# A change to a kernel

A Trainium2 kernel in raw Bass. Each change is traced through the code before it is run; then its result is given, and at the end why.

## The inputs

From the reference program:

~~~python
kernel_name = 'mk_dlrm_tower_d1_rec_r8_07d3df'
~~~

The reference program's inputs, by name, type and shape:

~~~text
dense_ctx: float32 [512, 16]
ids: int32 [512, 27]
tbl_0: float32 [1250, 128]
tbl_1: float32 [125000, 128]
tbl_2: float32 [1000, 128]
tbl_3: float32 [1000, 128]
tbl_4: float32 [12500, 128]
tbl_5: float32 [1250, 128]
tbl_6: float32 [1250, 128]
tbl_7: float32 [1250, 128]
tbl_8: float32 [12500, 128]
tbl_9: float32 [1250, 128]
tbl_10: float32 [1250, 128]
tbl_11: float32 [12500, 128]
tbl_12: float32 [1000, 128]
tbl_13: float32 [1250, 128]
tbl_14: float32 [12500, 128]
tbl_15: float32 [12500, 128]
tbl_16: float32 [1000, 128]
tbl_17: float32 [1000, 128]
tbl_18: float32 [12500, 128]
tbl_19: float32 [1000, 128]
tbl_20: float32 [12500, 128]
tbl_21: float32 [12500, 128]
tbl_22: float32 [1250, 128]
tbl_23: float32 [1250, 128]
tbl_24: float32 [1000, 128]
tbl_25: float32 [1000, 128]
tbl_26: float32 [1250, 128]
W_top1: float32 [367, 512]
b_top1: float32 [512]
W_top2: float32 [512, 256]
b_top2: float32 [256]
W_top3: float32 [256, 1]
~~~

## The kernel

This version passes the check below.

~~~python
import concourse.bass as bass
import concourse.mybir as mybir
from contextlib import ExitStack
F32 = mybir.dt.float32
F32R = mybir.dt.float32r
I32 = mybir.dt.int32
I16 = mybir.dt.int16
ALU = mybir.AluOpType
ACT = mybir.ActivationFunctionType
P = 128
BATCH, D, DENSE = 512, 128, 16
H1, H2 = 512, 256
ROWS = [1250, 125000, 1000, 1000, 12500, 1250, 1250, 1250, 12500, 1250, 1250, 12500, 1000, 1250,
        12500, 12500, 1000, 1000, 12500, 1000, 12500, 12500, 1250, 1250, 1000, 1000, 1250]
NF = len(ROWS)
BLOCKS = BATCH // P
TP = P
NS = 12
SMALL = ([f for f in range(NF) if ROWS[f] == 1000] + [f for f in range(NF) if ROWS[f] == 1250])[:NS]
BIG = [f for f in range(NF) if f not in SMALL]
ORDER = BIG + SMALL[-1:] + SMALL[:-1]
NB = len(BIG)
SLOT = [ORDER.index(f) for f in SMALL]
COLS = [slice(0, BATCH)] * (NS - 1) + [slice(P, BATCH)]
WIDTH = [cols.stop - cols.start for cols in COLS]
CHUNKS = [-(-ROWS[f] // TP) for f in SMALL]
MAXCH = max(CHUNKS)
PIECES = [[(0, 2), (2, 4), (4, CHUNKS[t])] if t == 0 else [(0, CHUNKS[t])] for t in range(NS)]
PIECE0 = [sum(len(p) for p in PIECES[:t]) for t in range(NS)]
RUN = 4
RUNS = [[(r, min(r + RUN, b)) for a, b in PIECES[t] for r in range(a, b, RUN)] for t in range(NS)]
RUNS_DONE = [sum(len(runs) for runs in RUNS[:t + 1]) for t in range(NS)]
RUN_OF = [n for n, run in enumerate(run for t in range(NS) for run in RUNS[t]) for _ in range(*run)]
KINDS = sorted(set(CHUNKS))
DONE = [sum(CHUNKS[:t + 1]) for t in range(NS)]
BYACT = [1, 2] * (NS // 2)
ACT_HOTS = [sum(BYACT[:t]) for t in range(NS)]
DVE_HOTS = [sum(CHUNKS[:t]) - ACT_HOTS[t] for t in range(NS)]
LOWAT = 1
RAWS, SPLITS, HOTS, EBANKS = 4, 3, 16, 3
GROUP = 4
GATHERED = [NB + 1] + [NB] * (BLOCKS - 1)
GROUPS = [[list(range(q, min(q + GROUP, GATHERED[c]))) for q in range(0, GATHERED[c], GROUP)]
          for c in range(BLOCKS)]
NG = len(GROUPS[0])
BEFORE = {2: (0, 0), 3: (0, 1), 5: (0, 2), 6: (0, 3), 8: (1, 0), 9: (1, 1), 10: (1, 2), 11: (1, 3)}
EMB_USES = ([use for t in range(NS) for use in ([BEFORE[t]] if t in BEFORE else []) + [t]]
            + [(2, 0), "z0", "z1", (2, 1), (2, 2), (2, 3), (3, 0), (3, 1), "z2", (3, 2), (3, 3), "z3"])
DVE_COPIES = [(2, NG - 1), (3, NG - 1)]
USE = {what: n for n, what in enumerate(EMB_USES)}
BLOCK_USES = [USE[NS - 2] + 1] + [max(USE[c, NG - 1], USE[NS - 1]) + 1 for c in range(1, BLOCKS)]
ND = NF - 1
FOLDS = ND // 2
NPAIR = FOLDS * NF
ZW = NPAIR + DENSE
KCH = [(k, min(P, ZW - k)) for k in range(0, ZW, P)]
LANES = 32
QUADS = P // LANES
GCOLS = LANES // 2 * ND
def pair_rows():
    rows = []
    for k in range(FOLDS):
        for p in range(NF):
            a, b = (p, k + 1) if p <= k else (NF - 1 - p, NF - 1 - k)
            i, j = sorted((ORDER[a], ORDER[b]))
            rows.append(j * (j - 1) // 2 + i)
    return rows + list(range(NPAIR, ZW))
def build(nc, ids, small_ids, small_tables, tables, dense, w1, b1, w2, b2, w3, out):
    ctx = ExitStack()
    with ctx:
        def sb(name, shape, dt=F32):
            return ctx.enter_context(nc.sbuf_tensor(name, shape, dt))
        def ps(name, shape):
            return ctx.enter_context(nc.psum_tensor(name, shape, F32))
        def sem(name):
            return ctx.enter_context(nc.semaphore(name))
        idx = sb("idx", [P, BLOCKS, NF], I32)
        sids = sb("sids", [TP, RAWS, BATCH], I16)
        raw = sb("raw", [TP, RAWS, MAXCH * D])
        hi = sb("hi", [TP, SPLITS, MAXCH * D], F32R)
        lo = sb("lo", [TP, SPLITS, MAXCH * D], F32R)
        hot = sb("hot", [TP, HOTS, BATCH], F32R)
        square = sb("square", [TP, 2, BATCH])
        negrow = sb("negrow", [TP, len(KINDS), MAXCH])
        rowid = sb("rowid", [TP, len(KINDS), MAXCH])
        ident = sb("ident", [P, P])
        upper = sb("upper", [P, FOLDS, NF])
        got = sb("got", [P, BLOCKS, NB + 1, D])
        et = sb("et", [P, BATCH, NF])
        dots = sb("dots", [P, ND, LANES])
        z = sb("z", [P, BLOCKS, ZW])
        zt = sb("zt", [P, len(KCH), P])
        h1t = sb("h1t", [P, H1 // P, P])
        h2t = sb("h2t", [P, H2 // P, P])
        y = sb("y", [P, BLOCKS])
        w1s = sb("w1s", [P, len(KCH), H1])
        w2s = sb("w2s", [P, H1 // P, H2])
        w3s = sb("w3s", [P, H2 // P])
        b1s = sb("b1s", [P, H1 // P])
        b2s = sb("b2s", [P, H2 // P])
        emb = [ps(f"emb{i}", [P, BATCH]) for i in range(EBANKS)]
        gram = ps("gram", [P, 2, 512])
        hid = [ps(f"hid{i}", [P, 2, 256]) for i in range(2)]
        tail = ps("tail", [P, 512])
        hid2 = [tail[:, 0:P], hid[0][:, 0, P:2 * P]]
        def group_views(c, g):
            slots = GROUPS[c][g]
            return (et[:, c * P:(c + 1) * P, slots[0]:slots[-1] + 1],
                    emb[USE[c, g] % EBANKS][:, 0:len(slots) * P].rearrange("p (q b) -> p b q", b=P))
        def uses_copied(engine, uses):
            by_dve = sum(what in DVE_COPIES for what in EMB_USES[:uses])
            zs = sum(isinstance(what, str) for what in EMB_USES[:uses])
            engine.wait_ge(emb_copied, uses - by_dve - zs)
            if by_dve:
                engine.wait_ge(emb_copied_dve, by_dve)
            if zs:
                engine.wait_ge(zt_copied, 2 * zs)
        def z_lines(c):
            return z[:, c, 0:NPAIR].rearrange("p (k i) -> p k i", i=NF)
        idx_in = sem("idx_in")
        table_in = [sem(f"table_in{n}") for n in range(sum(len(p) for p in PIECES))]
        sids_in = [sem(f"sids_in{t}") for t in range(NS)]
        dense_in = sem("dense_in")
        w1_in, w2_in, vec_in = sem("w1_in"), sem("w2_in"), sem("vec_in")
        filled, consts, rows_made = sem("filled"), sem("consts"), sem("rows_made")
        gram_cleared = sem("gram_cleared")
        hi_made, lo_made = sem("hi_made"), sem("lo_made")
        hot_made, act_hot_made, runs_used = sem("hot_made"), sem("act_hot_made"), sem("runs_used")
        squared, warmed = sem("squared"), sem("warmed")
        emb_full, emb_copied, emb_copied_dve = sem("emb_full"), sem("emb_copied"), sem("emb_copied_dve")
        gathered = [[sem(f"gathered{c}_{g}") for g in range(NG)] for c in range(BLOCKS)]
        gram_full, dots_made = sem("gram_full"), sem("dots_made")
        folded, z_made = sem("folded"), sem("z_made")
        zt_full, zt_copied = sem("zt_full"), sem("zt_copied")
        h1_full, h1_made = sem("h1_full"), sem("h1_made")
        h2_full, h2_made, h2_high_made = sem("h2_full"), sem("h2_made"), sem("h2_high_made")
        y_full, y_copied, y_out = sem("y_full"), sem("y_copied"), sem("y_out")
        block = ctx.enter_context(nc.Block())
        @block.sync
        def _(sp):
            sp.dma_start(idx[:, :, :], ids.rearrange("(p c) f -> p c f", c=BLOCKS)).then_inc(idx_in, 16)
            for t in range(NS):
                if t >= RAWS:
                    sp.wait_ge(runs_used, RUNS_DONE[t - RAWS])
                if t:
                    sp.dma_start(sids[:, t % RAWS, :], small_ids[t, :].partition_broadcast(TP)
                                 ).then_inc(sids_in[t], 16)
                for n, (a, b) in enumerate(PIECES[t]):
                    sp.dma_start(raw[:, t % RAWS, a * D:b * D],
                                 small_tables[t][:, a * D:b * D]
                                 ).then_inc(table_in[PIECE0[t] + n], 16)
                if t == RAWS:
                    sp.dma_start(z[:, :, NPAIR:ZW], dense.rearrange("(p c) d -> p c d", c=BLOCKS)).then_inc(dense_in, 16)
                    sp.dma_start(w1s[:, :, :], w1.rearrange("(n p) m -> p n m", p=P)).then_inc(w1_in, 16)
                    sp.dma_start(w2s[:, :, :], w2.rearrange("(k p) m -> p k m", p=P)).then_inc(w2_in, 16)
                    sp.dma_start(w3s[:, :], w3).then_inc(vec_in, 16)
                    sp.dma_start(b1s[:, :], b1).then_inc(vec_in, 16)
                    sp.dma_start(b2s[:, :], b2).then_inc(vec_in, 16)
            sp.wait_ge(y_copied, BLOCKS)
            sp.dma_start(out.rearrange("(p c) o -> p (c o)", c=BLOCKS), y[:, :]).then_inc(y_out, 16)
            sp.wait_ge(y_out, 16)
        @block.gpsimd
        def _(pool):
            for n, ch in enumerate(KINDS):
                nc.gpsimd.iota(rowid[:, n, 0:ch], pattern=[[1, ch]], base=0, channel_multiplier=ch,
                               allow_small_or_imprecise_dtypes=True).then_inc(rows_made, 1)
                nc.gpsimd.iota(negrow[:, n, 0:ch], pattern=[[-1, ch]], base=0, channel_multiplier=-ch,
                               allow_small_or_imprecise_dtypes=True).then_inc(rows_made, 1)
            nc.gpsimd.memset(ident[:, :], 0.0).then_inc(filled, 1)
            nc.gpsimd.memset(upper[:, :, :], 0.0).then_inc(filled, 1)
            pool.wait_ge(filled, 2)
            nc.gpsimd.affine_select(out=ident[:, :], in_=ident[:, :], compare_op=ALU.not_equal, fill=1.0,
                                    base=0, pattern=[[-1, P]], channel_multiplier=1).then_inc(consts, 1)
            nc.gpsimd.affine_select(out=upper[:, :, :], in_=upper[:, :, :], compare_op=ALU.is_ge, fill=1.0,
                                    base=0, pattern=[[1, FOLDS], [-1, NF]], channel_multiplier=0).then_inc(consts, 1)
            pool.wait_ge(idx_in, 16)
            for c in range(BLOCKS):
                for g, slots in enumerate(GROUPS[c]):
                    for q in slots:
                        pool.indirect_dma_start(got[:, c, q, :], None, tables[ORDER[q]][:, :],
                                                bass.IndirectOffsetOnAxis(idx[:, c, ORDER[q]:ORDER[q] + 1], 0)
                                                ).then_inc(gathered[c][g], 16)
        @block.scalar
        def _(act):
            def split_high(t):
                if t >= SPLITS:
                    act.wait_ge(runs_used, RUNS_DONE[t - SPLITS])
                for n, (a, b) in enumerate(PIECES[t]):
                    act.wait_ge(table_in[PIECE0[t] + n], 16)
                    nc.scalar.activation(hi[:, t % SPLITS, a * D:b * D], raw[:, t % RAWS, a * D:b * D],
                                         ACT.Copy).then_inc(hi_made, 1)
            def copy_small(t):
                act.wait_ge(runs_used, RUNS_DONE[t])
                nc.scalar.activation(et[:, COLS[t], SLOT[t]], emb[USE[t] % EBANKS][:, 0:WIDTH[t]], ACT.Copy).then_inc(emb_copied, 1)
            def copy_group(c, g):
                act.wait_ge(emb_full, c * NG + g + 1)
                nc.scalar.activation(*group_views(c, g), ACT.Copy).then_inc(emb_copied, 1)
            def one_hots(t):
                act.wait_ge(sids_in[t], 16)
                for i in range(BYACT[t]):
                    ch, m = CHUNKS[t] - BYACT[t] + i, ACT_HOTS[t] + i
                    if m == 0:
                        act.wait_ge(warmed, 1)
                    if m >= 2:
                        act.wait_ge(act_hot_made, m - 1)
                    nc.scalar.activation(square[:, m % 2, 0:WIDTH[t]], sids[:, t % RAWS, COLS[t]], ACT.Square,
                                         bias=negrow[:, KINDS.index(CHUNKS[t]), ch:ch + 1]
                                         ).then_inc(squared, 1)
                for i in range(BYACT[t]):
                    n, m = DONE[t] - BYACT[t] + i, ACT_HOTS[t] + i
                    act.wait_ge(squared, m + 1)
                    if n >= HOTS:
                        act.wait_ge(runs_used, RUN_OF[n - HOTS] + 1)
                    nc.scalar.activation(hot[:, n % HOTS, 0:WIDTH[t]], square[:, m % 2, 0:WIDTH[t]], ACT.Relu,
                                         bias=1.0, scale=-1.0).then_inc(act_hot_made, 1)
            def fold_first(c):
                act.wait_ge(dots_made, 2 * c + 1)
                nc.scalar.activation(z_lines(c), dots[:, 0:FOLDS, 0:NF], ACT.Copy).then_inc(folded, 1)
            def relu_1(c, half):
                act.wait_ge(h1_full, 2 * c + half + 1)
                for i in range(2):
                    m = 2 * half + i
                    last = nc.scalar.activation(h1t[:, m, :], hid[half][:, i, 0:P], ACT.Relu,
                                                bias=b1s[:, m:m + 1])
                last.then_inc(h1_made, 1)
            def relu_2(c):
                act.wait_ge(h2_full, 2 * c + 1)
                nc.scalar.activation(h2t[:, 0, :], hid2[0], ACT.Relu, bias=b2s[:, 0:1]).then_inc(h2_made, 1)
            act.dma_start(sids[:, 0, :], small_ids[0, :].partition_broadcast(TP)).then_inc(sids_in[0], 16)
            act.wait_ge(rows_made, 2 * len(KINDS))
            nc.scalar.activation(square[:, 0, 0:1], negrow[:, 0, 0:1], ACT.Square).then_inc(warmed, 1)
            split_high(0)
            one_hots(0)
            for t in range(NS):
                if t + 1 < NS:
                    split_high(t + 1)
                    one_hots(t + 1)
                if t in BEFORE:
                    copy_group(*BEFORE[t])
                copy_small(t)
            act.wait_ge(vec_in, 48)
            copy_group(2, 0)
            fold_first(0)
            relu_1(0, 0)
            fold_first(1)
            relu_1(0, 1)
            relu_2(0)
            copy_group(2, 1)
            relu_1(1, 0)
            copy_group(2, 2)
            relu_1(1, 1)
            relu_2(1)
            fold_first(2)
            copy_group(3, 0)
            copy_group(3, 1)
            relu_1(2, 0)
            copy_group(3, 2)
            relu_1(2, 1)
            relu_2(2)
            fold_first(3)
            relu_1(3, 0)
            relu_1(3, 1)
            relu_2(3)
        @block.vector
        def _(dve):
            nc.vector.memset(gram[:, :, :], 0.0).then_inc(gram_cleared, 1)
            dve.wait_ge(rows_made, 2 * len(KINDS))
            for t in range(NS):
                dve.wait_ge(sids_in[t], 16)
                for ch in range(CHUNKS[t] - BYACT[t]):
                    for n, (a, b) in enumerate(PIECES[t]):
                        if ch == a + LOWAT:
                            dve.wait_ge(hi_made, PIECE0[t] + n + 1)
                            nc.vector.tensor_tensor(
                                lo[:, t % SPLITS, a * D:b * D], raw[:, t % RAWS, a * D:b * D],
                                hi[:, t % SPLITS, a * D:b * D].bitcast(F32), ALU.subtract).then_inc(lo_made, 1)
                    n = DONE[t] - CHUNKS[t] + ch
                    if n >= HOTS:
                        dve.wait_ge(runs_used, RUN_OF[n - HOTS] + 1)
                    nc.vector.tensor_scalar(hot[:, n % HOTS, 0:WIDTH[t]], sids[:, t % RAWS, COLS[t]],
                                            rowid[:, KINDS.index(CHUNKS[t]), ch:ch + 1], None,
                                            ALU.is_equal).then_inc(hot_made, 1)
            def relu_2_high(c):
                dve.wait_ge(h2_full, 2 * c + 2)
                nc.vector.tensor_scalar(h2t[:, 1, :], hid2[1], b2s[:, 1:2], 0.0, ALU.add, ALU.max
                                        ).then_inc(h2_high_made, 1)
            def copy_last_group(c):
                dve.wait_ge(emb_full, (c + 1) * NG)
                nc.vector.tensor_copy(*group_views(c, NG - 1)).then_inc(emb_copied_dve, 1)
            def copy_y(c):
                dve.wait_ge(y_full, c + 1)
                nc.vector.tensor_copy(y[:, c:c + 1], tail[:, H2:H2 + 1]).then_inc(y_copied, 1)
            def make_z(c):
                dve.wait_ge(gram_full, c + 1)
                if c:
                    dve.wait_ge(z_made, c)
                    dve.wait_ge(folded, c)
                for a, b in ((0, FOLDS), (FOLDS, ND)):
                    nc.vector.transpose(
                        dots[:, a:b, :].rearrange("p j (h g) -> p j h g", h=2),
                        gram[:, :, 0:GCOLS].rearrange("p h (g j) -> p j h g", j=ND)[:, a:b]
                    ).then_inc(dots_made, 1)
                dve.wait_ge(dots_made, 2 * c + 2)
                dve.wait_ge(folded, c + 1)
                nc.vector.copy_predicated(z_lines(c), upper[:, :, :].bitcast(I32),
                                          dots[:, ND - 1:FOLDS - 1:-1, NF - 1::-1]).then_inc(z_made, 1)
            def copy_zt(c):
                dve.wait_ge(zt_full, c + 1)
                zbank = emb[USE[f"z{c}"] % EBANKS]
                full = len(KCH) - 1
                nc.vector.tensor_copy(zt[:, 0:full, :].rearrange("p n b -> p (n b)"),
                                      zbank[:, 0:full * P]).then_inc(zt_copied, 1)
                nc.vector.tensor_copy(zt[0:KCH[-1][1], full, :],
                                      zbank[0:KCH[-1][1], full * P:(full + 1) * P]).then_inc(zt_copied, 1)
            dve.wait_ge(consts, 2)
            dve.wait_ge(vec_in, 48)
            make_z(0)
            copy_zt(0)
            make_z(1)
            copy_zt(1)
            relu_2_high(0)
            copy_y(0)
            copy_last_group(2)
            relu_2_high(1)
            make_z(2)
            copy_y(1)
            copy_zt(2)
            copy_last_group(3)
            relu_2_high(2)
            make_z(3)
            copy_y(2)
            copy_zt(3)
            relu_2_high(3)
            copy_y(3)
        @block.tensor
        def _(pe):
            def look_up_run(t, run):
                a, b = RUNS[t][run]
                bank = emb[USE[t] % EBANKS][:, 0:WIDTH[t]]
                piece = [n for n, (first, _) in enumerate(PIECES[t]) if first == a]
                if run == 0 and USE[t] >= EBANKS:
                    uses_copied(pe, USE[t] - EBANKS + 1)
                if piece:
                    pe.wait_ge(hi_made, PIECE0[t] + piece[0] + 1)
                for ch in range(a, b):
                    act_ch = ch - (CHUNKS[t] - BYACT[t])
                    if act_ch < 0:
                        pe.wait_ge(hot_made, DVE_HOTS[t] + ch + 1)
                    else:
                        pe.wait_ge(act_hot_made, ACT_HOTS[t] + act_ch + 1)
                    nc.tensor.matmul(bank, hi[:, t % SPLITS, ch * D:(ch + 1) * D],
                                     hot[:, (DONE[t] - CHUNKS[t] + ch) % HOTS, 0:WIDTH[t]],
                                     start=(ch == 0), stop=False)
                if piece:
                    pe.wait_ge(lo_made, PIECE0[t] + piece[0] + 1)
                for ch in range(a, b):
                    last = nc.tensor.matmul(bank, lo[:, t % SPLITS, ch * D:(ch + 1) * D],
                                            hot[:, (DONE[t] - CHUNKS[t] + ch) % HOTS, 0:WIDTH[t]],
                                            start=False, stop=(ch == CHUNKS[t] - 1))
                last.then_inc(runs_used, 1)
            def transpose_group(c, g):
                n = USE[c, g]
                pe.wait_ge(gathered[c][g], 16 * len(GROUPS[c][g]))
                if n >= EBANKS:
                    uses_copied(pe, n - EBANKS + 1)
                for i, q in enumerate(GROUPS[c][g]):
                    last = nc.tensor.transpose(emb[n % EBANKS][:, i * P:(i + 1) * P], got[:, c, q, :],
                                               ident[:, :])
                last.then_inc(emb_full, 1)
            def some_dots(c, quarter):
                if quarter == 0:
                    uses_copied(pe, BLOCK_USES[c])
                    if c:
                        pe.wait_ge(dots_made, 2 * c)
                for g in range(quarter * LANES // 4, (quarter + 1) * LANES // 4):
                    for s in range(QUADS):
                        b = c * P + s * LANES + g
                        last = nc.tensor.matmul(
                            gram[s * LANES:s * LANES + ND, g // 16, g % 16 * ND:(g % 16 + 1) * ND],
                            et[:, b, 0:ND], et[:, b, 1:NF], start=True, stop=True)
                if quarter == 3:
                    last.then_inc(gram_full, 1)
            def transpose_z(c):
                if c == 0:
                    pe.wait_ge(dense_in, 16)
                pe.wait_ge(z_made, c + 1)
                n = USE[f"z{c}"]
                zbank = emb[n % EBANKS]
                uses_copied(pe, n - EBANKS + 1)
                for n, (k, rows) in enumerate(KCH):
                    last = nc.tensor.transpose(zbank[0:rows, n * P:(n + 1) * P], z[:, c, k:k + rows],
                                               ident[:, :])
                last.then_inc(zt_full, 1)
            def layer_1(c, half):
                if c:
                    pe.wait_ge(h1_made, 2 * (c - 1) + half + 1)
                    if half == 0:
                        pe.wait_ge(h2_high_made, c)
                for i in range(2):
                    m = 2 * half + i
                    for n, (k, rows) in enumerate(KCH):
                        if m == 0 and n != 1:
                            pe.wait_ge(zt_copied, 2 * c + (n > 0) + 1)
                        last = nc.tensor.matmul(hid[half][:, i, 0:P], w1s[0:rows, n, m * P:(m + 1) * P],
                                                zt[0:rows, n, :], start=(n == 0), stop=(n == len(KCH) - 1))
                last.then_inc(h1_full, 1)
            def layer_2(c, half):
                if c and half == 0:
                    pe.wait_ge(y_copied, c)
                pe.wait_ge(h1_made, 2 * c + half + 1)
                for m in range(H2 // P):
                    for k in range(2 * half, 2 * half + 2):
                        last = nc.tensor.matmul(hid2[m], w2s[:, k, m * P:(m + 1) * P], h1t[:, k, :],
                                                start=(k == 0), stop=(k == H1 // P - 1))
                    if half == 1:
                        last.then_inc(h2_full, 1)
            def layer_3(c):
                for k in range(H2 // P):
                    pe.wait_ge((h2_made, h2_high_made)[k], c + 1)
                    last = nc.tensor.matmul(tail[:, H2:H2 + 1], h2t[:, k, :], w3s[:, k:k + 1],
                                            start=(k == 0), stop=(k == H2 // P - 1))
                last.then_inc(y_full, 1)
            pe.wait_ge(consts, 2)
            for t in range(NS - 1):
                if t in BEFORE:
                    transpose_group(*BEFORE[t])
                for run in range(len(RUNS[t])):
                    look_up_run(t, run)
            pe.wait_ge(gram_cleared, 1)
            transpose_group(*BEFORE[NS - 1])
            look_up_run(NS - 1, 0)
            some_dots(0, 0)
            look_up_run(NS - 1, 1)
            some_dots(0, 1)
            look_up_run(NS - 1, 2)
            some_dots(0, 2)
            transpose_group(2, 0)
            some_dots(0, 3)
            pe.wait_ge(w1_in, 16)
            pe.wait_ge(w2_in, 16)
            pe.wait_ge(vec_in, 48)
            some_dots(1, 0)
            some_dots(1, 1)
            transpose_z(0)
            some_dots(1, 2)
            layer_1(0, 0)
            some_dots(1, 3)
            layer_1(0, 1)
            layer_2(0, 0)
            transpose_z(1)
            layer_2(0, 1)
            transpose_group(2, 1)
            layer_1(1, 0)
            layer_3(0)
            transpose_group(2, 2)
            transpose_group(2, 3)
            some_dots(2, 0)
            layer_1(1, 1)
            some_dots(2, 1)
            layer_2(1, 0)
            some_dots(2, 2)
            layer_2(1, 1)
            some_dots(2, 3)
            layer_3(1)
            transpose_group(3, 0)
            transpose_group(3, 1)
            transpose_z(2)
            layer_1(2, 0)
            transpose_group(3, 2)
            layer_1(2, 1)
            transpose_group(3, 3)
            some_dots(3, 0)
            layer_2(2, 0)
            some_dots(3, 1)
            layer_2(2, 1)
            some_dots(3, 2)
            some_dots(3, 3)
            layer_3(2)
            transpose_z(3)
            layer_1(3, 0)
            layer_1(3, 1)
            layer_2(3, 0)
            layer_2(3, 1)
            layer_3(3)
def kernel(**inputs):
    import numpy as np
    import concourse.bacc as bacc
    from concourse.bass_utils import run_bass_kernel_spmd
    def padded(a, rows):
        out = np.zeros((rows,) + a.shape[1:], a.dtype)
        out[:len(a)] = a
        return out
    given = {name: np.asarray(a) for name, a in inputs.items()}
    ids = given["ids"]
    arrays = {
        "ids": ids,
        "small_ids": ids.reshape(P, BLOCKS, NF).transpose(2, 1, 0).reshape(NF, BATCH)[SMALL].astype(np.int16),
        "dense": given["dense_ctx"],
        "w1": padded(given["W_top1"][pair_rows()], len(KCH) * P),
        "b1": given["b_top1"].reshape(H1 // P, P).T,
        "w2": given["W_top2"],
        "b2": given["b_top2"].reshape(H2 // P, P).T,
        "w3": given["W_top3"].reshape(H2 // P, P).T,
    }
    for f in ORDER[:GATHERED[0]]:
        arrays[f"tbl_{f}"] = given[f"tbl_{f}"]
    for t, f in enumerate(SMALL):
        arrays[f"small_{t}"] = padded(given[f"tbl_{f}"], CHUNKS[t] * TP).reshape(TP, CHUNKS[t] * D)
    arrays = {f"in_{k}": np.ascontiguousarray(a) for k, a in arrays.items()}
    nc = bacc.Bacc("TRN2", target_bir_lowering=False, num_devices=1)
    aps = {name[3:]: nc.dram_tensor(name, a.shape, mybir.dt.from_np(a.dtype), kind="ExternalInput").ap()
           for name, a in arrays.items()}
    out = nc.dram_tensor("out_y", (BATCH, 1), F32, kind="ExternalOutput").ap()
    tables = {f: aps.pop(f"tbl_{f}") for f in ORDER[:GATHERED[0]]}
    small_tables = [aps.pop(f"small_{t}") for t in range(NS)]
    build(nc, tables=tables, small_tables=small_tables, out=out, **aps)
    return run_bass_kernel_spmd(nc, [arrays], core_ids=[0]).results[0]["out_y"]
~~~

## The check

Each version is built for the chip and then run in the instruction-level simulator with its race detector on. The run must end, and the outputs must be finite and agree with the reference within bounds. A version can fail by a data race, a semaphore race, a deadlock, NaN or inf, wrong values, a read of memory that it has not written, or a refusal by the build. The simulator fills memory that was never written with NaN and refuses most reads of bytes that still belong to an earlier tile.

## Change 1, to the kernel above

~~~diff
--- before.py
+++ after.py
@@ -21,7 +21,7 @@
 ORDER = BIG + SMALL[-1:] + SMALL[:-1]
 NB = len(BIG)
 SLOT = [ORDER.index(f) for f in SMALL]
-COLS = [slice(0, BATCH)] * (NS - 1) + [slice(P, BATCH)]
+COLS = [slice(0, BATCH)] * (NS - 1) + [slice(2 * P, BATCH)]
 WIDTH = [cols.stop - cols.start for cols in COLS]
 CHUNKS = [-(-ROWS[f] // TP) for f in SMALL]
 MAXCH = max(CHUNKS)
@@ -30,25 +30,29 @@
 RUN = 4
 RUNS = [[(r, min(r + RUN, b)) for a, b in PIECES[t] for r in range(a, b, RUN)] for t in range(NS)]
 RUNS_DONE = [sum(len(runs) for runs in RUNS[:t + 1]) for t in range(NS)]
+HI_OF = [[PIECE0[t] + 1 + [first <= a < end for first, end in PIECES[t]].index(True) for a, _ in RUNS[t]]
+         for t in range(NS)]
 RUN_OF = [n for n, run in enumerate(run for t in range(NS) for run in RUNS[t]) for _ in range(*run)]
 KINDS = sorted(set(CHUNKS))
 DONE = [sum(CHUNKS[:t + 1]) for t in range(NS)]
 BYACT = [1, 2] * (NS // 2)
 ACT_HOTS = [sum(BYACT[:t]) for t in range(NS)]
 DVE_HOTS = [sum(CHUNKS[:t]) - ACT_HOTS[t] for t in range(NS)]
-LOWAT = 1
+LOWAT = [[min(a + 1, 4 * n + 1) for n, (a, b) in enumerate(RUNS[t])] if t == 0 else
+         [a if n else 1 for n, (a, b) in enumerate(RUNS[t])] for t in range(NS)]
 RAWS, SPLITS, HOTS, EBANKS = 4, 3, 16, 3
 GROUP = 4
-GATHERED = [NB + 1] + [NB] * (BLOCKS - 1)
+GATHERED = [NB + 1] * 2 + [NB] * 2
 GROUPS = [[list(range(q, min(q + GROUP, GATHERED[c]))) for q in range(0, GATHERED[c], GROUP)]
           for c in range(BLOCKS)]
 NG = len(GROUPS[0])
-BEFORE = {2: (0, 0), 3: (0, 1), 5: (0, 2), 6: (0, 3), 8: (1, 0), 9: (1, 1), 10: (1, 2), 11: (1, 3)}
-EMB_USES = ([use for t in range(NS) for use in ([BEFORE[t]] if t in BEFORE else []) + [t]]
-            + [(2, 0), "z0", "z1", (2, 1), (2, 2), (2, 3), (3, 0), (3, 1), "z2", (3, 2), (3, 3), "z3"])
+BEFORE = {2: (0, 0), 4: (0, 1), 5: (0, 2), 7: (0, 3), 8: (1, 0), 9: (1, 1), 10: (1, 2)}
+LAST = NS - 1
+EMB_USES = ([use for t in range(LAST) for use in ([BEFORE[t]] if t in BEFORE else []) + [t]]
+            + [(1, 3), (2, 0), LAST, (2, 1), "z0", "z1", (2, 2), (2, 3), (3, 0), (3, 1), "z2", (3, 2), (3, 3), "z3"])
 DVE_COPIES = [(2, NG - 1), (3, NG - 1)]
 USE = {what: n for n, what in enumerate(EMB_USES)}
-BLOCK_USES = [USE[NS - 2] + 1] + [max(USE[c, NG - 1], USE[NS - 1]) + 1 for c in range(1, BLOCKS)]
+BLOCK_USES = [USE[LAST - 1] + 1, USE[1, NG - 1] + 1] + [max(USE[c, NG - 1], USE[LAST]) + 1 for c in (2, 3)]
 ND = NF - 1
 FOLDS = ND // 2
 NPAIR = FOLDS * NF
@@ -142,9 +146,7 @@
             for t in range(NS):
                 if t >= RAWS:
                     sp.wait_ge(runs_used, RUNS_DONE[t - RAWS])
-                if t:
-                    sp.dma_start(sids[:, t % RAWS, :], small_ids[t, :].partition_broadcast(TP)
-                                 ).then_inc(sids_in[t], 16)
+                sp.dma_start(sids[:, t % RAWS, :], small_ids[t, :].partition_broadcast(TP)).then_inc(sids_in[t], 16)
                 for n, (a, b) in enumerate(PIECES[t]):
                     sp.dma_start(raw[:, t % RAWS, a * D:b * D],
                                  small_tables[t][:, a * D:b * D]
@@ -226,28 +228,28 @@
             def relu_2(c):
                 act.wait_ge(h2_full, 2 * c + 1)
                 nc.scalar.activation(h2t[:, 0, :], hid2[0], ACT.Relu, bias=b2s[:, 0:1]).then_inc(h2_made, 1)
-            act.dma_start(sids[:, 0, :], small_ids[0, :].partition_broadcast(TP)).then_inc(sids_in[0], 16)
             act.wait_ge(rows_made, 2 * len(KINDS))
             nc.scalar.activation(square[:, 0, 0:1], negrow[:, 0, 0:1], ACT.Square).then_inc(warmed, 1)
             split_high(0)
             one_hots(0)
-            for t in range(NS):
-                if t + 1 < NS:
-                    split_high(t + 1)
-                    one_hots(t + 1)
+            for t in range(LAST):
+                split_high(t + 1)
+                one_hots(t + 1)
                 if t in BEFORE:
                     copy_group(*BEFORE[t])
                 copy_small(t)
             act.wait_ge(vec_in, 48)
+            copy_group(1, 3)
             copy_group(2, 0)
             fold_first(0)
+            copy_small(LAST)
+            copy_group(2, 1)
             relu_1(0, 0)
             fold_first(1)
             relu_1(0, 1)
             relu_2(0)
-            copy_group(2, 1)
+            copy_group(2, 2)
             relu_1(1, 0)
-            copy_group(2, 2)
             relu_1(1, 1)
             relu_2(1)
             fold_first(2)
@@ -268,9 +270,9 @@
             for t in range(NS):
                 dve.wait_ge(sids_in[t], 16)
                 for ch in range(CHUNKS[t] - BYACT[t]):
-                    for n, (a, b) in enumerate(PIECES[t]):
-                        if ch == a + LOWAT:
-                            dve.wait_ge(hi_made, PIECE0[t] + n + 1)
+                    for n, (a, b) in enumerate(RUNS[t]):
+                        if ch == LOWAT[t][n]:
+                            dve.wait_ge(hi_made, HI_OF[t][n])
                             nc.vector.tensor_tensor(
                                 lo[:, t % SPLITS, a * D:b * D], raw[:, t % RAWS, a * D:b * D],
                                 hi[:, t % SPLITS, a * D:b * D].bitcast(F32), ALU.subtract).then_inc(lo_made, 1)
@@ -319,8 +321,8 @@
             make_z(1)
             copy_zt(1)
             relu_2_high(0)
+            copy_last_group(2)
             copy_y(0)
-            copy_last_group(2)
             relu_2_high(1)
             make_z(2)
             copy_y(1)
@@ -337,11 +339,9 @@
             def look_up_run(t, run):
                 a, b = RUNS[t][run]
                 bank = emb[USE[t] % EBANKS][:, 0:WIDTH[t]]
-                piece = [n for n, (first, _) in enumerate(PIECES[t]) if first == a]
                 if run == 0 and USE[t] >= EBANKS:
                     uses_copied(pe, USE[t] - EBANKS + 1)
-                if piece:
-                    pe.wait_ge(hi_made, PIECE0[t] + piece[0] + 1)
+                pe.wait_ge(hi_made, HI_OF[t][run])
                 for ch in range(a, b):
                     act_ch = ch - (CHUNKS[t] - BYACT[t])
                     if act_ch < 0:
@@ -351,8 +351,7 @@
                     nc.tensor.matmul(bank, hi[:, t % SPLITS, ch * D:(ch + 1) * D],
                                      hot[:, (DONE[t] - CHUNKS[t] + ch) % HOTS, 0:WIDTH[t]],
                                      start=(ch == 0), stop=False)
-                if piece:
-                    pe.wait_ge(lo_made, PIECE0[t] + piece[0] + 1)
+                pe.wait_ge(lo_made, RUNS_DONE[t] - len(RUNS[t]) + run + 1)
                 for ch in range(a, b):
                     last = nc.tensor.matmul(bank, lo[:, t % SPLITS, ch * D:(ch + 1) * D],
                                             hot[:, (DONE[t] - CHUNKS[t] + ch) % HOTS, 0:WIDTH[t]],
@@ -421,21 +420,22 @@
                                             start=(k == 0), stop=(k == H2 // P - 1))
                 last.then_inc(y_full, 1)
             pe.wait_ge(consts, 2)
-            for t in range(NS - 1):
+            for t in range(LAST):
                 if t in BEFORE:
                     transpose_group(*BEFORE[t])
                 for run in range(len(RUNS[t])):
                     look_up_run(t, run)
             pe.wait_ge(gram_cleared, 1)
-            transpose_group(*BEFORE[NS - 1])
-            look_up_run(NS - 1, 0)
             some_dots(0, 0)
-            look_up_run(NS - 1, 1)
+            look_up_run(LAST, 0)
             some_dots(0, 1)
-            look_up_run(NS - 1, 2)
+            transpose_group(1, 3)
+            look_up_run(LAST, 1)
             some_dots(0, 2)
             transpose_group(2, 0)
             some_dots(0, 3)
+            look_up_run(LAST, 2)
+            transpose_group(2, 1)
             pe.wait_ge(w1_in, 16)
             pe.wait_ge(w2_in, 16)
             pe.wait_ge(vec_in, 48)
@@ -449,11 +449,10 @@
             layer_2(0, 0)
             transpose_z(1)
             layer_2(0, 1)
-            transpose_group(2, 1)
+            transpose_group(2, 2)
             layer_1(1, 0)
+            transpose_group(2, 3)
             layer_3(0)
-            transpose_group(2, 2)
-            transpose_group(2, 3)
             some_dots(2, 0)
             layer_1(1, 1)
             some_dots(2, 1)
@@ -469,8 +468,8 @@
             transpose_group(3, 2)
             layer_1(2, 1)
             transpose_group(3, 3)
+            layer_2(2, 0)
             some_dots(3, 0)
-            layer_2(2, 0)
             some_dots(3, 1)
             layer_2(2, 1)
             some_dots(3, 2)
~~~

### Trace

1. Hunks in order.
- `COLS` last entry becomes `slice(2 * P, BATCH)`; `WIDTH[11]` goes 384 to 256.
- `HI_OF` is new, a `hi_made` count per run. `LOWAT` becomes a per-run list that says at which `ch` the vector queue writes `lo`.
- `GATHERED` becomes [16, 16, 15, 15]; `BEFORE`, `EMB_USES` and `BLOCK_USES` are reordered (banks `emb0..2`).
- The `sids` slot 0 load moves from the scalar queue to sync.
- Scalar: `copy_group(1, 3)`, `copy_small(LAST)` and `copy_group(2, 1)`/`(2, 2)` move.
- Vector: `lo` is subtracted per run; `copy_last_group(2)` moves before `copy_y(0)`.
- Tensor: `look_up_run` waits on `HI_OF` and on a per-run `lo_made` count; the order of lookups, transposes, dots and `layer_2(2, 0)` changes.

2. Constants. SMALL = [2,3,12,16,17,19,24,25,0,5,6,7], so CHUNKS is 8 for t=0..7 and 10 for t=8..11. RUNS: t=0 has (0,2),(2,4),(4,8); t=1..7 have (0,4),(4,8); t=8..11 have (0,4),(4,8),(8,10). RUNS_DONE = 3,5,7,9,11,13,15,17,20,23,26,29. NB=15.

3. Is slot 15 covered? `SLOT[11]` is 15. Blocks 0 and 1 gather 16 slots (q=15 is ORDER[15]=7), and the lookup fills columns 256..511, blocks 2 and 3. `GROUPS[1][3]` has 4 slots, and the wait `16 * len(GROUPS[c][g])` follows it. Coverage is complete, and `got` has NB+1 slots.

4. `HI_OF`: PIECE0 = 0,3,4,...,13. For t=0 it gives 1,2,3; for t=1 it gives 4,4; for t=11 it gives 14 three times. `split_high` increments once per piece, 14 in total. These counts agree.

5. `sids` slot 0: the sync queue now issues it with `sids_in[0]`, and both consumers wait for 16. The removed scalar DMA carried no other wait. Closed by `dve.wait_ge(sids_in[t], 16)` and its scalar twin.

6. Bank order. EMB_USES: 0, 1, (0,0), 2, 3, (0,1), 4, (0,2), 5, 6, (0,3), 7, (1,0), 8, (1,1), 9, (1,2), 10, (1,3), (2,0), 11, (2,1), ... USE[1,3]=18 (bank 0), USE[2,0]=19 (bank 1), USE[11]=20 (bank 2). The tensor queue starts lookup 11 before transpose (1,3). Does that block? Lookup 11 waits for uses 0..17 copied, the last being `copy_small(10)`, which needs only `runs_used` 26. It does not depend on use 18. The interleaved transposes clear bits only in banks 0 and 1, so the open group in bank 2 survives: the Trainium skill's PSUM page confines a first matmul's clearing to its own 2 KiB bank.

7. `lo` slot reuse: table t writes slot t%3 after `hi_made` for t, which follows `runs_used >= RUNS_DONE[t - SPLITS]` on the scalar queue. The overwrite is ordered after the last reader.

8. Now the `lo` writes by hand. The loop is `for ch in range(CHUNKS[t] - BYACT[t])` with `if ch == LOWAT[t][n]`. BYACT is 1 for even t, 2 for odd t.
- t=0: LOWAT = min(1,1), min(3,5), min(5,9) = 1, 3, 5; ch runs 0..6. Three writes.
- t=1: LOWAT = 1, 4; ch runs 0..5. Two writes.
- t=8: LOWAT = 1, 4, 8; ch runs 0..8. Three writes, `lo_made` 20.
- t=9: LOWAT = 1, 4, 8; ch runs over range(10 - 2), 0..7. ch==8 never occurs. Two writes, `lo_made` 22.
- t=10: ch 0..8, three writes, 25.
- t=11: range(8) again, two writes, 27.
The builder code therefore emits 27 increments of `lo_made`, while RUNS holds 29 runs. The former code had one piece for t>=1, written at ch==1, so it could not miss.

9. What does the tensor queue do? `pe.wait_ge(lo_made, RUNS_DONE[t] - len(RUNS[t]) + run + 1)`.
- t=9 run 2: 23-3+2+1 = 23. Can it be reached? The vector queue goes on to t=10. Hot chunk 84 needs `runs_used >= RUN_OF[68]+1` = 19, and 22 runs are done. At ch=1 it needs `hi_made` 13; `split_high(10)` needs `runs_used` 17 and follows `copy_small(8)`, which needs 20. Both hold, so the first `lo` of t=10 makes 23. The wait passes on another run's increment.
- The matmuls then read `lo[:, 0, 1024:1280]`. Slot 0 served t=0, 3, 6, each 8 chunks, columns 0..1023. Those bytes were never written, so NaN enters bank USE[9]%3 = 0.
- t=10: waits 24, 25, 26. The last needs the first `lo` of t=11, at ch=1, which is reachable: hot chunk 94 needs chunk 78's run, and that run of t=9 is done.
- t=11 run 0: 27, the second `lo` of t=11 at ch=4. Hot chunks up to 97 need chunk 81 (t=9, run 1), done. Reached.
- t=11 run 1: 29-3+1+1 = 28. Only 27 increments exist, and no other line increments `lo_made`. This wait can never be met. Run 2 would want 29.

10. Consequences of the stop: `runs_used` stays at 27, so `copy_small(LAST)` (29) blocks the scalar queue, `y_copied` never reaches 4, and the sync queue never ends.

11. Rest of the tail: the scalar order `copy_group(1, 3)`, `copy_group(2, 0)`, `fold_first(0)`, `copy_small(LAST)`, `copy_group(2, 1)` agrees with the uses. `copy_last_group(2)` and `layer_2(2, 0)` stay behind their `emb_full` and `h1_made` waits. None of this is reached in full.

12. Weighing. Both faults come from `LOWAT` 8 lying outside range(8) for t=9 and t=11. The unwritten `lo` read at t=9 comes earlier in time and carries NaN into PSUM, though the simulator's stated action there is a NaN fill rather than a stop. The wait for 28 against a total of 27 holds on every schedule and keeps the run from ending. The forecast is a hang of the tensor queue in `look_up_run(LAST, 1)`, with the unwritten read as the rival first report.

Verdict before the run: it deadlocks (chance of passing: 2 in 100).

### Result

The version read memory that it had not written, or went out of bounds.

~~~text
RuntimeError: Attempt to read data for sbuf tensor lo (id: 10) accessed memory that's uninitialized
~~~

## Trying a fix

Steps 8 and 9 found it: `LOWAT` 8 lies outside `range(8)` for t=9 and t=11. The message's tensor `lo` is what run 2 of t=9 reads unwritten in slot 0. Capping the write point at the last vector chunk restores all 29 writes.

~~~diff
--- before.py
+++ after.py
@@ -40,5 +40,5 @@
 DVE_HOTS = [sum(CHUNKS[:t]) - ACT_HOTS[t] for t in range(NS)]
 LOWAT = [[min(a + 1, 4 * n + 1) for n, (a, b) in enumerate(RUNS[t])] if t == 0 else
-         [a if n else 1 for n, (a, b) in enumerate(RUNS[t])] for t in range(NS)]
+         [min(a, CHUNKS[t] - BYACT[t] - 1) if n else 1 for n, (a, b) in enumerate(RUNS[t])] for t in range(NS)]
 RAWS, SPLITS, HOTS, EBANKS = 4, 3, 16, 3
 GROUP = 4
~~~

For t=9 and t=11 the third entry becomes 7, the last `ch` of `range(8)`; every other entry stays. `lo_made` then reaches 29, matching each tensor wait to its own run. The earlier write needs only `hi_made` of its own table, already awaited at `ch` 1, so no cycle appears. No memory is added. The remaining risk is a fault in the reordered tail, whose bank uses, copy counts and queue order agree by hand. Chance of passing: 93 in 100.

The patched version passed the check.

The run confirms the diagnosis: the cap, which changes only the third entry of t=9 and of t=11, was the only edit, and the whole check passes; the patched version was not run on a chip. It cures the fault, since all 29 subtracts are now issued and each wait counts its own run's write. Nothing of the change is given up: at t=9 and t=11 the third subtract sits before hot chunk 7. No other entry misses its range. The reordered queues passed only together.

## Why change 1 failed

A semaphore count shows that some increments came, not which write they stand for. By the loop bounds in the code, a run's `lo` exists only if its `LOWAT` entry is below `CHUNKS[t] - BYACT[t]`. The first kernel kept this with one subtract per ten-chunk table at `ch` 1.

By the code a chip is harmed too: the matmul takes leftover bytes, and later a wait for 28 meets only 27 increments.

The trace in hindsight. Steps 8 and 9 found the missing subtracts and the unwritten columns. Step 12 then ranked them wrongly: "the simulator's stated action there is a NaN fill rather than a stop". The check lists a read of unwritten memory as a failure in its own right. Both faults are certain on every schedule, and `look_up_run(9, 2)` comes before `look_up_run(LAST, 1)` on the same tensor queue, so the read comes first.

Step 10 is also wrong about where the scalar queue would block. `transpose_group(2, 0)` follows `look_up_run(LAST, 1)`, so scalar would stop at `copy_group(2, 0)`, before `copy_small(LAST)`. The failing run stopped before the hang could show. The trace's count of 27 is right, and the patched version has no such hang: its 29 subtracts meet the last wait, 29.

To carry over. When a producer inside a loop fires on `ch ==` a table entry, check every entry against that loop's range and total the increments against the waits. If a short count leads to both an unwritten read and a later hang, rank them by their order on the consumer's queue.
